# Moving one gathered row column per round of edge groups from Pool's indirect DMA to single-row copies issued by SP in product_edges

A Trainium2 kernel in raw Bass, reviewed for correctness before it was run.

## The reference

~~~python
import numpy as np
import jax
import jax.numpy as jnp
def _softmax(x, axis=-1):
    return jax.nn.softmax(x, axis=axis)
def _gelu(x):
    return jax.nn.gelu(x, approximate=True)
def _silu(x):
    return jax.nn.silu(x)
def _sigmoid(x):
    return jax.nn.sigmoid(x)
def _layernorm(x, axis=-1, eps=1e-05):
    m = jnp.mean(x, axis=axis, keepdims=True)
    v = jnp.var(x, axis=axis, keepdims=True)
    return (x - m) / jnp.sqrt(v + eps)
def _scatter_add(tgt, idx, src, axis=0):
    return tgt.at[idx].add(src)
def _segment_sum(src, seg, n):
    return jax.ops.segment_sum(src, seg, n)
kernel_name = 'mk_gnn_resnorm_d2_gnn_r8_2baa54'
def setup_inputs(seed: int=0):
    np.random.seed(seed)
    _w = jnp.asarray
    def _rec_inputs():
        import jax
        import jax.numpy as jnp
        _gk = jax.random.key(seed)
        x = -0.0003713 + 1 * jax.random.normal(jax.random.fold_in(_gk, 1), (12500, 128), jnp.float32)
        _s = jax.random.randint(jax.random.fold_in(_gk, 2), (200000,), 0, 12500, jnp.int32)
        _d = jax.random.randint(jax.random.fold_in(_gk, 3), (200000,), 0, 12500, jnp.int32)
        _loop = jnp.arange(12500, dtype=jnp.int32)
        src = jnp.concatenate([_s, _d, _loop])
        dst = jnp.concatenate([_d, _s, _loop])
        _o = jnp.argsort(dst, stable=True)
        src = src[_o]
        dst = dst[_o]
        edge_attr_4 = 0.00109026 + 0.999989 * jax.random.normal(jax.random.fold_in(_gk, 12), (412500, 4), jnp.float32)
        edge_attr_64 = 0.000103221 + 1.00003 * jax.random.normal(jax.random.fold_in(_gk, 13), (412500, 64), jnp.float32)
        node_vec1 = jax.random.uniform(jax.random.fold_in(_gk, 15), (12500, 1), jnp.float32, 0.0, 1)
        return (x, src, dst, edge_attr_4, edge_attr_64, node_vec1)
    x, src, dst, edge_attr_4, edge_attr_64, node_vec1 = _rec_inputs()
    def _L0_gnn_setup():
        import jax, jax.numpy as jnp
        import numpy as np
        N = 12500
        E = 200000
        D_IN = 128
        D_H = 128
        PROP_STEP = 2
        def _degree_norms(src, dst):
            ones = jnp.ones((src.shape[0],), dtype=jnp.float32)
            deg_out = jax.ops.segment_sum(ones, src, num_segments=N)
            deg_in = jax.ops.segment_sum(ones, dst, num_segments=N)
            dout = jnp.maximum(deg_out, 1.0) ** (-0.5)
            din = jnp.maximum(deg_in, 1.0) ** (-0.5)
            return (dout, din)
        def _gcn_conv(x, src, dst, dout, din, W, b):
            m = (x * dout[:, None])[src]
            agg = jax.ops.segment_sum(m, dst, num_segments=N)
            return agg * din[:, None] @ W + b
        key = jax.random.key(seed)
        k = jax.random.split(key, 6)
        in_feat = jax.random.normal(k[0], (N, D_IN), dtype=jnp.float32)
        edge_index = jax.random.randint(k[1], (2, E), 0, N, dtype=jnp.int64)
        s1 = 1.0 / np.sqrt(D_IN)
        s2 = 1.0 / np.sqrt(D_H)
        W1 = jax.random.normal(k[2], (D_IN, D_H), dtype=jnp.float32) * s1
        b1 = jnp.zeros((D_H,), dtype=jnp.float32)
        W2 = jax.random.normal(k[3], (D_H, D_H), dtype=jnp.float32) * s2
        b2 = jnp.zeros((D_H,), dtype=jnp.float32)
        return {'in_feat': in_feat, 'edge_index': edge_index, 'W1': W1, 'b1': b1, 'W2': W2, 'b2': b2}
    _L0_gnn_all = _L0_gnn_setup()
    _L0_gnn_in = {k: v for k, v in _L0_gnn_all.items() if k in ('W1', 'b1', 'W2', 'b2')}
    del _L0_gnn_all
    def _L1_gnn_setup():
        import jax, jax.numpy as jnp
        import numpy as np
        MUL = 32
        N_NODES = 6250
        N_EDGES = 100000
        NUM_NEIGHBORS = 16.0
        SQRT3 = 3.0 ** 0.5
        SILU_NORM = 1.679
        def split_irreps(x):
            x0 = x[..., :MUL]
            x1 = x[..., MUL:].reshape(x.shape[:-1] + (MUL, 3))
            return (x0, x1)
        def merge_irreps(x0, x1):
            return jnp.concatenate([x0, x1.reshape(x1.shape[:-2] + (MUL * 3,))], axis=-1)
        def fctp_scalar(x0, x1, a, W0, W1, fan_in):
            s = a / jnp.sqrt(jnp.asarray(fan_in, x0.dtype))
            o0 = x0 @ W0 * s
            o1 = jnp.einsum('nud,uw->nwd', x1, W1) * s[..., None]
            return (o0, o1)
        key = jax.random.key(seed)
        ks = jax.random.split(key, 17)
        inp = dict(node_input=jax.random.normal(ks[0], (N_NODES, 4 * MUL), jnp.float32), node_attr=jnp.ones((N_NODES, 1), jnp.float32), edge_src=jax.random.randint(ks[1], (N_EDGES,), 0, N_NODES), edge_dst=jax.random.randint(ks[2], (N_EDGES,), 0, N_NODES), edge_attr=jax.random.normal(ks[3], (N_EDGES, 4), jnp.float32), edge_scalars=jax.random.normal(ks[4], (N_EDGES, 64), jnp.float32))
        p = lambda k, sh: jax.random.normal(k, sh, jnp.float32)
        inp.update(W_sc0=p(ks[5], (MUL, MUL)), W_sc1=p(ks[6], (MUL, MUL)), W_l1_0=p(ks[7], (MUL, MUL)), W_l1_1=p(ks[8], (MUL, MUL)), W_fc1=p(ks[9], (64, 64)), W_fc2=p(ks[10], (64, 4 * MUL)), W_l2_A0=p(ks[11], (MUL, MUL)), W_l2_B0=p(ks[12], (MUL, MUL)), W_l2_C1=p(ks[13], (MUL, MUL)), W_l2_D1=p(ks[14], (MUL, MUL)), W_l3_A=p(ks[15], (MUL, 1)), W_l3_B=p(ks[16], (MUL, 1)))
        return inp
    _L1_gnn_all = _L1_gnn_setup()
    _L1_gnn_in = {k: v for k, v in _L1_gnn_all.items() if k in ('W_sc0', 'W_sc1', 'W_l1_0', 'W_l1_1', 'W_fc1', 'W_fc2', 'W_l2_A0', 'W_l2_B0', 'W_l2_C1', 'W_l2_D1', 'W_l3_A', 'W_l3_B')}
    del _L1_gnn_all
    return {'x': x, 'src': src, 'dst': dst, 'edge_attr_4': edge_attr_4, 'edge_attr_64': edge_attr_64, 'node_vec1': node_vec1, 'L0_gnn_W1': _L0_gnn_in['W1'], 'L0_gnn_b1': _L0_gnn_in['b1'], 'L0_gnn_W2': _L0_gnn_in['W2'], 'L0_gnn_b2': _L0_gnn_in['b2'], 'L1_gnn_W_sc0': _L1_gnn_in['W_sc0'], 'L1_gnn_W_sc1': _L1_gnn_in['W_sc1'], 'L1_gnn_W_l1_0': _L1_gnn_in['W_l1_0'], 'L1_gnn_W_l1_1': _L1_gnn_in['W_l1_1'], 'L1_gnn_W_fc1': _L1_gnn_in['W_fc1'], 'L1_gnn_W_fc2': _L1_gnn_in['W_fc2'], 'L1_gnn_W_l2_A0': _L1_gnn_in['W_l2_A0'], 'L1_gnn_W_l2_B0': _L1_gnn_in['W_l2_B0'], 'L1_gnn_W_l2_C1': _L1_gnn_in['W_l2_C1'], 'L1_gnn_W_l2_D1': _L1_gnn_in['W_l2_D1'], 'L1_gnn_W_l3_A': _L1_gnn_in['W_l3_A'], 'L1_gnn_W_l3_B': _L1_gnn_in['W_l3_B']}
def reference(x, src, dst, edge_attr_4, edge_attr_64, node_vec1, L0_gnn_W1, L0_gnn_b1, L0_gnn_W2, L0_gnn_b2, L1_gnn_W_sc0, L1_gnn_W_sc1, L1_gnn_W_l1_0, L1_gnn_W_l1_1, L1_gnn_W_fc1, L1_gnn_W_fc2, L1_gnn_W_l2_A0, L1_gnn_W_l2_B0, L1_gnn_W_l2_C1, L1_gnn_W_l2_D1, L1_gnn_W_l3_A, L1_gnn_W_l3_B):
    import jax
    import jax.numpy as jnp
    def _L0_gnn_ref(in_feat, edge_index, W1, b1, W2, b2):
        import jax, jax.numpy as jnp
        import numpy as np
        N = 12500
        E = 200000
        D_IN = 128
        D_H = 128
        PROP_STEP = 2
        def _degree_norms(src, dst):
            ones = jnp.ones((src.shape[0],), dtype=jnp.float32)
            deg_out = jax.ops.segment_sum(ones, src, num_segments=N)
            deg_in = jax.ops.segment_sum(ones, dst, num_segments=N)
            dout = jnp.maximum(deg_out, 1.0) ** (-0.5)
            din = jnp.maximum(deg_in, 1.0) ** (-0.5)
            return (dout, din)
        def _gcn_conv(x, src, dst, dout, din, W, b):
            m = (x * dout[:, None])[src]
            agg = jax.ops.segment_sum(m, dst, num_segments=N)
            return agg * din[:, None] @ W + b
        src, dst = (edge_index[0], edge_index[1])
        dout, din = _degree_norms(src, dst)
        h = _gcn_conv(in_feat, src, dst, dout, din, W1, b1)
        for _ in range(1, PROP_STEP):
            h = _gcn_conv(h, src, dst, dout, din, W2, b2)
        return h
    def _L1_gnn_ref(node_input, node_attr, edge_src, edge_dst, edge_attr, edge_scalars, W_sc0, W_sc1, W_l1_0, W_l1_1, W_fc1, W_fc2, W_l2_A0, W_l2_B0, W_l2_C1, W_l2_D1, W_l3_A, W_l3_B):
        import jax, jax.numpy as jnp
        import numpy as np
        MUL = 32
        N_NODES = 6250
        N_EDGES = 100000
        NUM_NEIGHBORS = 16.0
        SQRT3 = 3.0 ** 0.5
        SILU_NORM = 1.679
        def split_irreps(x):
            x0 = x[..., :MUL]
            x1 = x[..., MUL:].reshape(x.shape[:-1] + (MUL, 3))
            return (x0, x1)
        def merge_irreps(x0, x1):
            return jnp.concatenate([x0, x1.reshape(x1.shape[:-2] + (MUL * 3,))], axis=-1)
        def fctp_scalar(x0, x1, a, W0, W1, fan_in):
            s = a / jnp.sqrt(jnp.asarray(fan_in, x0.dtype))
            o0 = x0 @ W0 * s
            o1 = jnp.einsum('nud,uw->nwd', x1, W1) * s[..., None]
            return (o0, o1)
        n = node_input.shape[0]
        x0, x1 = split_irreps(node_input)
        h = SILU_NORM * jax.nn.silu(edge_scalars @ (W_fc1 / 8.0))
        weight = h @ (W_fc2 / 8.0)
        sc0, sc1 = fctp_scalar(x0, x1, node_attr, W_sc0, W_sc1, MUL)
        f0, f1 = fctp_scalar(x0, x1, node_attr, W_l1_0, W_l1_1, MUL)
        g0 = f0[edge_src]
        g1 = f1[edge_src]
        e0 = edge_attr[:, :1]
        e1 = edge_attr[:, 1:]
        wA, wC, wD, wB = (weight[:, :MUL], weight[:, MUL:2 * MUL], weight[:, 2 * MUL:3 * MUL], weight[:, 3 * MUL:])
        outA = wA * g0 * e0
        outB = wB * jnp.einsum('euk,ek->eu', g1, e1) / SQRT3
        outC = (wC * g0)[..., None] * e1[:, None, :]
        outD = wD[..., None] * g1 * e0[..., None]
        seg = lambda v: jax.ops.segment_sum(v, edge_dst, num_segments=n)
        inv = 1.0 / jnp.sqrt(jnp.asarray(NUM_NEIGHBORS, node_input.dtype))
        mA, mB, mC, mD = (seg(outA) * inv, seg(outB) * inv, seg(outC) * inv, seg(outD) * inv)
        s = node_attr / 8.0
        c0 = (mA @ W_l2_A0 + mB @ W_l2_B0) * s
        c1 = (jnp.einsum('nud,uw->nwd', mC, W_l2_C1) + jnp.einsum('nud,uw->nwd', mD, W_l2_D1)) * s[..., None]
        angle = 0.1 * (mA @ W_l3_A + mB @ W_l3_B) * s
        cos, sin = (jnp.cos(angle), jnp.sin(angle))
        return cos * merge_irreps(sc0, sc1) + sin * merge_irreps(c0, c1)
    edge_index = jnp.stack([src, dst])
    x = _layernorm(x + _L0_gnn_ref(x, edge_index, L0_gnn_W1, L0_gnn_b1, L0_gnn_W2, L0_gnn_b2), axis=-1)
    x = _layernorm(x + _L1_gnn_ref(x, node_vec1, src, dst, edge_attr_4, edge_attr_64, L1_gnn_W_sc0, L1_gnn_W_sc1, L1_gnn_W_l1_0, L1_gnn_W_l1_1, L1_gnn_W_fc1, L1_gnn_W_fc2, L1_gnn_W_l2_A0, L1_gnn_W_l2_B0, L1_gnn_W_l2_C1, L1_gnn_W_l2_D1, L1_gnn_W_l3_A, L1_gnn_W_l3_B), axis=-1)
    return x
_drawn_inputs = setup_inputs
def setup_inputs(seed=0):
    import zlib
    import numpy as np
    out = dict(_drawn_inputs(seed))
    spreads = {'L0_gnn_b1': (0.0, 0.1), 'L0_gnn_b2': (0.0, 0.1)}
    factors = {'edge_attr_4': 2.798,
     'edge_attr_64': 2.788,
     'L1_gnn_W_l1_0': 3.378,
     'L1_gnn_W_l1_1': 3.021,
     'L1_gnn_W_fc1': 2.822,
     'L1_gnn_W_fc2': 2.771,
     'L1_gnn_W_l2_A0': 7.547,
     'L1_gnn_W_l2_B0': 8.0,
     'L1_gnn_W_l2_C1': 4.421,
     'L1_gnn_W_l2_D1': 4.667,
     'L1_gnn_W_l3_A': 4.381,
     'L1_gnn_W_l3_B': 2.967,
     'L1_gnn_W_sc0': 5.346,
     'L1_gnn_W_sc1': 3.109}
    for name, (base, spread) in spreads.items():
        noise = np.random.default_rng([zlib.crc32(name.encode()), seed]).standard_normal(out[name].shape)
        drawn = base * np.exp(spread * noise) if base else spread * noise
        out[name] = jnp.asarray(drawn.astype(out[name].dtype))
    for name, factor in factors.items():
        out[name] = (out[name] * factor).astype(out[name].dtype)
    return out
~~~

## The kernel before

This version passed the check below.

Parts that the change does not touch are left out, as marked.

~~~python
from contextlib import ExitStack
import numpy as np
import concourse.bass as bass
from concourse import mybir
from concourse.alu_op_type import AluOpType as ALU
ACT = mybir.ActivationFunctionType
AX = mybir.AxisListType
F32 = mybir.dt.float32
BF16 = mybir.dt.bfloat16
I32 = mybir.dt.int32
I16 = mybir.dt.int16
F16 = mybir.dt.float16
U8 = mybir.dt.uint8
F32R = mybir.dt.float32r
P = 128
N = 12500
E = 412500
D = 128
MUL = 32
ES = 64
NB = -(-N // P)
TAIL = N - (NB - 1) * P
T = 8
GE = P * T
NG = -(-E // GE)
SLOTS = 8
FAR = 1 << 14
TC = -(-NG // P)
QB = 4
WIDE = P // 2
LAST = (NB + 1) * P - WIDE
NQ = (NB - 1) // QB
PEELED = 8
AHEAD = 4
assert PEELED % AHEAD == 0 and NQ % AHEAD == 0
EPS = 1e-5
HI = NB
OWN = 7
JG = NB // OWN
SLOT = 64
STEP = 4
COARSE = 32
FINE = 128
STEPS = -(-E // (STEP * COARSE)) * COARSE + 6 * COARSE
MC = -(-STEPS // (COARSE * P))
PAIRS = NB // 2
KEYS = 2 * HI
BATCH = 16
UNIT = 4
UNITS_OF = P // UNIT
UBANKS = 2
URING = 3
LAG = 2
STAGED = 4
MISS = 256
BLK = 2 * P
assert JG * OWN == NB and PAIRS * 2 == NB and E % STEP == 0 and P % BATCH == 0 and BATCH % UNIT == 0
PART = 10
SPAN = 2 * BLK
NSPAN = -(-PAIRS // 2)
HCH = 7
NHC = HI // HCH
XSLOTS = 2
ASLOTS = 3
USLOTS = 3
UNITS = (2, 2, 2, 1)
LEADING = -4096
PAIR = 2
NP = -(-NB // PAIR)
LAGGING = 3
ROUNDS = NG // SLOTS
INNER = ROUNDS - LAGGING
assert NHC * HCH == HI
K_MSG = 1.679 / 8.0 / 4.0 / 8.0
K_DOT = K_MSG / 3.0 ** 0.5
K_F = 1.0 / 32.0 ** 0.5
PI = float(np.pi)
SINE_END = 3.1415925
ROUND = 1.5 * 2.0 ** 23
TAU_A = 6.28125
TAU_B = float(np.float32(np.floor((2 * np.pi - TAU_A) * 2.0 ** 21) / 2.0 ** 21))
TAU_C = float(np.float32(2 * np.pi - TAU_A - TAU_B))
# ... lines 83 to 91 left out
def split_rounds(engine, body):
# ... lines 93 to 97 left out
    for s in range(SLOTS):
        body(LAGGING * SLOTS + s, s, LAGGING, 0)
    with engine.Fori(LAGGING + 1, ROUNDS) as r:
        for s in range(SLOTS):
            body(r * SLOTS + s, s, r, r - LAGGING)
# ... lines 103 to 134 left out
def later(g, n):
    return not isinstance(g, int) or g >= n
def worked_out(engine, reg, value):
    if isinstance(value, int):
        return value
# ... lines 140 to 153 left out
class Constants:
    def __init__(self, nc, ctx, c, w):
        self.c, self.w, self.n_loads = c, w, 0
        def sb(name, shape, dt=F32):
            return ctx.enter_context(nc.sbuf_tensor(name, shape, dt))
        def sem(name):
            c.past_semaphores.append(ctx.enter_context(nc.semaphore(name)))
# ... lines 161 to 251 left out
class BoundsTable:
    def __init__(self, nc, ctx, c, dst_groups, bounds_dram, base_dram):
        self.nc = nc
        self.c, self.dst_groups, self.bounds_dram, self.base_dram = c, dst_groups, bounds_dram, base_dram
        def sb(name, shape, dt=F32):
            return ctx.enter_context(nc.sbuf_tensor(name, shape, dt))
        def sem(name):
            c.past_semaphores.append(ctx.enter_context(nc.semaphore(name)))
# ... lines 260 to 270 left out
    def load(self, sp):
        for i, n in enumerate(self.counts):
            sp.dma_start(self.dst[0:n, i, :], self.dst_groups[P * i:P * i + n, :]).then_inc(self.landed, 16)
    def store(self, sp):
        c = self.c
# ... lines 276 to 283 left out
    def work_out(self, dve):
        dve.memset(self.least[:], 0)
        dve.memset(self.most[:], 0).then_inc(self.step, 1)
        dve.wait_ge(self.step, 1)
        dve.wait_ge(self.landed, 16 * TC)
        for i, n in enumerate(self.counts):
            dve.tensor_reduce(self.least[0:n, i:i + 1], self.dst[0:n, i, :], AX.X, ALU.min)
            last = dve.tensor_reduce(self.most[0:n, i:i + 1], self.dst[0:n, i, :], AX.X, ALU.max)
        last.then_inc(self.step, 1)
        dve.wait_ge(self.step, 2)
        dve.tensor_scalar(self.most_in[:], self.most[:], float(NB * P - 1), None, ALU.min).then_inc(self.step, 1)
        dve.tensor_copy(self.bounds[:, :, 0], self.least[:]).then_inc(self.step, 1)
        dve.tensor_copy(self.base[:], self.least[:]).then_inc(self.step, 1)
        dve.wait_ge(self.step, 3)
        dve.tensor_scalar(self.bounds[:, :, 1], self.most_in[:], 1.0, None, ALU.add).then_inc(self.step, 1)
def find_rows(nc, c, w, coarse, fine, dst_groups, node_vec, bounds_dram, base_dram, row_i, own):
    ctx = ExitStack()
    with ctx:
        def sem(n):
            c.past_semaphores.append(ctx.enter_context(nc.semaphore("w_" + n)))
            return c.past_semaphores[-1]
        near_landed = c.near_landed
        HALF = JG // 2
        consts = Constants(nc, ctx, c, w)
        bounds = BoundsTable(nc, ctx, c, dst_groups, bounds_dram, base_dram)
        def sb(n, shape, dt=F32):
            return ctx.enter_context(nc.sbuf_tensor("w_" + n, shape, dt))
        WP = JG * P
# ... lines 312 to 325 left out
        vec_turned = ctx.enter_context(nc.psum_tensor("w_vec_turned", [P, 512], F32))
        quads = ctx.enter_context(nc.psum_tensor("w_quads", [P, 512], F32))
# ... lines 328 to 330 left out
        with nc.Block() as block:
            @block.sync
            def _(sp):
                sp.dma_start(marks_i[:], coarse).then_inc(landed, 16)
                bounds.load(sp)
                sp.wait_ge(vec_cleared, 1)
                sp.dma_start(vec_rows[0:NB - 1, :],
                             node_vec[0:(NB - 1) * P, :].rearrange("(b p) e -> b (p e)", p=P)).then_inc(vec_landed, 16)
                sp.dma_start(vec_rows[NB - 1:NB, 0:TAIL],
                             node_vec[(NB - 1) * P:N, :].rearrange("(b p) e -> b (p e)", b=1)).then_inc(vec_landed, 16)
                consts.load(sp)
                bounds.store(sp)
# ... lines 343 to 354 left out
            def _(dve):
# ... lines 356 to 359 left out
                dve.tensor_copy(own[:], own_i[:].rearrange("p j k -> p (j k)"))
                dve.wait_ge(landed, 16)
                dve.tensor_copy(marks_f[:], marks_i[:]).then_inc(made, 1)
                dve.wait_ge(made, 1)
# ... lines 364 to 403 left out
def count_edges(nc, c, pairs_of_edges, row_i, own, degree_dram, degree_rows, a_dram):
    ctx = ExitStack()
    with ctx:
        def sb(n, shape, dt=F32):
            return ctx.enter_context(nc.sbuf_tensor("a_" + n, shape, dt))
        def sem(n):
            c.past_semaphores.append(ctx.enter_context(nc.semaphore("a_" + n)))
# ... lines 411 to 434 left out
        sums = [ctx.enter_context(nc.psum_tensor(f"a_sums{i}", [P, UNIT, 256], F32)) for i in range(URING)]
        over_d = ctx.enter_context(nc.psum_tensor("a_over_d", [P, 512], F32))
        turned = ctx.enter_context(nc.psum_tensor("a_turned", [P, 2, 2 * P], F32))
# ... lines 438 to 443 left out
        ALL = PAIRS * UNITS_OF
        LINKS = 2
# ... lines 446 to 603 left out
def norm_degrees(nc, c, edges, degree_rows):
    ctx = ExitStack()
    with ctx:
        def sb(n, shape, dt=F32):
            return ctx.enter_context(nc.sbuf_tensor("s_" + n, shape, dt))
        def sem(n):
            return ctx.enter_context(nc.semaphore("s_" + n))
# ... lines 611 to 621 left out
        counts = ctx.enter_context(nc.psum_tensor("s_counts", [P, 2, 512], F32))
        turned = ctx.enter_context(nc.psum_tensor("s_turned", [P, 512], F32))
# ... lines 624 to 626 left out
        LINKS = 3
# ... lines 628 to 631 left out
        with nc.Block() as block:
            @block.sync
            def _(sp):
                with groups(sp, "sp") as g:
                    sp.wait_ge(group_past, sp.snap(g + 1))
                    sp.dma_start(ends[:], edges[bass.ds(g, 1)].rearrange("a p e -> p (a e)")).then_inc(ends_landed, 16)
            @block.gpsimd
            def _(pool):
# ... lines 640 to 642 left out
            def _(dve):
# ... lines 644 to 648 left out
                with groups(dve, "dve") as g:
                    dve.wait_ge(ends_landed, dve.snap(g * 16 + 16))
                    dve.tensor_scalar(hi_i[:], ends[:], 7, None, ALU.arith_shift_right)
                    dve.tensor_scalar(lo_i[:], ends[:], P - 1, None, ALU.bitwise_and)
                    dve.tensor_scalar(far[:], ends[:, T:2 * T], float(FAR), float(4 * FAR), ALU.is_ge, ALU.mult
                                      ).then_inc(chain, 1)
                    dve.wait_ge(chain, dve.snap(g * LINKS + 1))
                    dve.tensor_scalar(hi[:].rearrange("p k t -> p (k t)"), hi_i[:], c.ok_far[:, 0:1], None, ALU.add
                                      ).then_inc(chain, 1)
                    dve.tensor_copy(lo[:].rearrange("p k t -> p (k t)"), lo_i[:])
                    dve.wait_ge(chain, dve.snap(g * LINKS + 2))
                    dve.tensor_tensor(hi[:], hi[:], far[:, None, :].to_broadcast([P, 2, T]), ALU.add).then_inc(chain, 1)
                    dve.wait_ge(chain, dve.snap(g * LINKS + 3))
                    for k in range(2):
                        dve.tensor_tensor(hot_lo[:, k], c.iota[:, None, 0:P].to_broadcast([P, T, P]),
# ... lines 664 to 666 left out
                    last.then_inc(hot_ready, 1)
                    dve.wait_ge(counts_ready, dve.snap(g + 1))
                    dve.tensor_tensor(degree[:], degree[:], counts[:, :, 0:HI], ALU.add).then_inc(group_past, 1)
                    dve.wait_ge(group_past, dve.snap(g + 2))
                dve.tensor_scalar(least[:], degree[:], 1.0, None, ALU.max).then_inc(done, 1)
                dve.wait_ge(root_ready, 1)
# ... lines 673 to 677 left out
            def _(pe):
                pe.transpose(turned[:, 0:NB], degree_rows[:], c.ident[0:NB, 0:NB]).then_inc(turned_ready, 1)
                with groups(pe, "pe") as g:
                    pe.wait_ge(hot_ready, pe.snap(g + 1))
                    for k in range(2):
                        for t in range(T):
# ... lines 684 to 690 left out
def convolve_counts(nc, c, name, table, a_dram, acc, scaled=None):
    ctx = ExitStack()
    with ctx:
        def sb(n, shape, dt=F32):
            return ctx.enter_context(nc.sbuf_tensor(f"{name}_{n}", shape, dt))
        def sem(n):
            return ctx.enter_context(nc.semaphore(f"{name}_{n}"))
# ... lines 698 to 702 left out
        sums = [ctx.enter_context(nc.psum_tensor(f"{name}_sums{i}", [P, SPAN], F32)) for i in range(2)]
# ... lines 704 to 710 left out
        by_own = flat[:, 0:NB * P].rearrange("p (j q k) -> p j k q", q=P, k=OWN)
        def rows(dram, i):
            full = HCH if i < NHC - 1 else HCH - 1
            r0 = i * HCH * P
# ... lines 715 to 868 left out
def convolve_rest(nc, c, name, table, edges, acc):
    ctx = ExitStack()
    with ctx:
        def sb(n, shape, dt=F32):
            return ctx.enter_context(nc.sbuf_tensor(f"{name}_{n}", shape, dt))
        def sem(n):
            return ctx.enter_context(nc.semaphore(f"{name}_{n}"))
# ... lines 876 to 881 left out
        sums = ctx.enter_context(nc.psum_tensor(f"{name}_sums", [P, 512], F32))
# ... lines 883 to 889 left out
        with nc.Block() as block:
            @block.sync
            def _(sp):
                with groups(sp, "sp") as g:
                    sp.wait_ge(group_past, sp.snap(g + 1))
                    sp.dma_start(ends[:], edges[bass.ds(g, 1)].rearrange("a p e -> p (a e)")).then_inc(ends_landed, 16)
            @block.gpsimd
            def _(pool):
                landed_reg = pool.alloc_register(f"{name}_pool_landed")
                with groups(pool, "pool") as g:
                    landed = worked_out(pool, landed_reg, g * 16 + 16)
                    pool.wait_ge(ends_landed, 16)
                    pool.wait_ge(ends_landed, landed)
                    for t in range(T):
                        pool.indirect_dma_start(
                            out=rows[:, t, :], out_offset=None, in_=table,
                            in_offset=bass.IndirectOffsetOnAxis(ap=ends[:, t:t + 1], axis=0),
                        ).then_inc(rows_landed, 16)
            @block.vector
            def _(dve):
# ... lines 910 to 915 left out
                with groups(dve, "dve") as g:
                    dve.wait_ge(ends_landed, dve.snap(g * 16 + 16))
                    dve.tensor_scalar(rel[:], ends[:, T:2 * T], c.base[:, bass.ds(g, 1)], c.ok_far[:, 0:1],
                                      ALU.subtract, ALU.add).then_inc(rel_ready, 1)
# ... lines 920 to 937 left out
            def _(pe):
# ... lines 939 to 941 left out
                with groups(pe, "pe") as g:
                    rows_due = pe.snap(g * (16 * T) + 16 * T)
                    pe.load([first, past], c.bounds[0:1, bass.ds(g * 2, 2)])
                    with pe.Fori(first, past, WIDE):
                        pe.wait_ge(rows_landed, rows_due)
                        pe.wait_ge(hot_ready, visits)
                        for t in range(T):
# ... lines 949 to 951 left out
def first_nodes(nc, c, acc, table):
    ctx = ExitStack()
    with ctx:
        agg = ctx.enter_context(nc.sbuf_tensor("n1_agg", [P, 2, QB, P], F32))
        bias = ctx.enter_context(nc.sbuf_tensor("n1_bias", [P, 2, QB, D], F32))
        out = ctx.enter_context(nc.sbuf_tensor("n1_out", [P, 2, QB, D], F32))
        prod = [ctx.enter_context(nc.psum_tensor(f"n1_prod{b}", [P, QB, D], F32)) for b in range(2)]
        agg_ready, prod_ready, bias_ready, made = [
            ctx.enter_context(nc.semaphore("n1_" + n)) for n in ("agg_ready", "prod_ready", "bias_ready", "made")]
        stored = [ctx.enter_context(nc.semaphore(f"n1_stored{i}")) for i in range(2)]
        with nc.Block() as block:
# ... lines 963 to 1004 left out
            def _(sp):
                def body(i, b, blocks):
                    sp.wait_ge(made, i + 1)
                    for p, s, rows in rows_of(table, i, blocks):
                        sp.dma_start(rows, out[p, b, s]).then_inc(stored[b], 16)
                node_steps(sp, body)
                for b in range(2):
# ... lines 1012 to 1015 left out
class Norm:
    def __init__(self, nc, ctx, name):
        sb = lambda n, shape: ctx.enter_context(nc.sbuf_tensor(name + n, shape, F32))
# ... lines 1019 to 1048 left out
    def invert_root(self, dve, i, b, blocks):
        dve.wait_ge(self.root_ready, i + 1)
        dve.reciprocal(self.rstd[:, b, 0:len(blocks)], self.root[:, b, 0:len(blocks)]).then_inc(self.rstd_ready, 1)
    def invert_and_shift(self, dve, i, b, blocks):
        self.invert_root(dve, i, b, blocks)
# ... lines 1054 to 1069 left out
def second_nodes(nc, c, x, acc, x1_dram, table, skip_dram):
    ctx = ExitStack()
    with ctx:
        def sb(n, shape):
            return ctx.enter_context(nc.sbuf_tensor("n2_" + n, shape, F32))
        def sem(n):
            return ctx.enter_context(nc.semaphore("n2_" + n))
# ... lines 1077 to 1084 left out
        prod = [ctx.enter_context(nc.psum_tensor(f"n2_prod{b}", [P, QB, D], F32)) for b in range(2)]
        turned = ctx.enter_context(nc.psum_tensor("n2_turned", [P, QB, P], F32))
        both = [ctx.enter_context(nc.psum_tensor(f"n2_both{b}", [P, QB, 2 * D], F32)) for b in range(2)]
# ... lines 1088 to 1094 left out
        with nc.Block() as block:
            @block.sync
            def _(sp):
                def load(i, slot, blocks):
                    if later(i, AHEAD):
                        sp.wait_ge(xb_ready, i - (AHEAD - 1))
                    for p, sl, rows in rows_of(x, i, blocks):
                        sp.dma_start(xin[p, slot, sl], rows).then_inc(tail if blocks[-1] < P else landed[slot], 16)
                def store_x1(i, slot, blocks):
                    b = slot % 2
                    sp.wait_ge(x1_ready, i + 1)
                    for p, sl, rows in rows_of(x1_dram, i, blocks):
                        sp.dma_start(rows, x1[p, b, sl]).then_inc(x1_stored[b], 16)
                def store_features(i, slot, blocks):
                    b = slot % 2
                    sp.wait_ge(feat_ready, i + 1)
                    for dram, cols in ((table, slice(0, D)), (skip_dram, slice(D, 2 * D))):
                        for p, sl, rows in rows_of(dram, i, blocks):
                            sp.dma_start(rows, feat[p, b, sl, cols]).then_inc(feat_stored[b], 16)
                staged_steps(sp, [load, None, None, None, store_x1, None, None, store_features], AHEAD)
                for b in range(2):
# ... lines 1116 to 1167 left out
            def _(pool):
                def add_bias(i, slot, blocks):
                    b = slot % 2
                    if blocks[-1] < P:
                        pool.wait_ge(tail, 16 * len(blocks))
                    else:
                        pool.wait_ge(landed[slot], (i - slot) * (16 // AHEAD) + 16)
                    if later(i, 2):
                        pool.wait_ge(y_ready, i - 1)
                    if blocks[-1] == P:
                        last = pool.tensor_tensor(xb[:, b], xin[:, slot], c.b2[:, None, :].to_broadcast([P, QB, D]),
                                                  ALU.add)
                    else:
                        for j, n in enumerate(blocks):
                            last = pool.tensor_tensor(xb[0:n, b, j], xin[0:n, slot, j], c.b2[0:n], ALU.add)
                    last.then_inc(xb_ready, 1)
                staged_steps(pool, [add_bias], AHEAD)
            @block.vector
            def _(dve):
                dve.memset(turned[:], 0.0)
                s.clear(dve)
                def residual(i, b, blocks):
                    dve.wait_ge(xb_ready, i + 1)
                    dve.wait_ge(prod_ready, i + 1)
                    if later(i, 2):
                        dve.wait_ge(x1_ready, i - 1)
                    for j, n in enumerate(blocks):
                        last = dve.scalar_tensor_tensor(y[0:n, b, j], prod[b][0:n, j, :],
                                                        c.din[0:n, bass.ds(i * QB + j, 1)], xb[0:n, b, j],
                                                        ALU.mult, ALU.add)
                    last.then_inc(y_ready, 1)
# ... lines 1199 to 1202 left out
                    s.invert_root(dve, i, b, blocks)
                    if later(i, 2):
                        dve.wait_ge(turned_ready, i - 1)
                        dve.wait_ge(x1_stored[b], (i - b) * 8)
                    s.apply(dve, y[:, b], x1[:, b], i, b, blocks).then_inc(x1_ready, 1)
                staged_steps(dve, [residual, normalise])
def product_edges(nc, c, table, edges, attr, scalars, acc, x1_dram, skip_dram, out_dram):
    ctx = ExitStack()
    with ctx:
        def sb(n, shape, dt=F32):
            return ctx.enter_context(nc.sbuf_tensor("t_" + n, shape, dt))
        def ps(n, shape=(P, 512)):
            return ctx.enter_context(nc.psum_tensor("t_" + n, list(shape), F32))
        def sem(n):
            return ctx.enter_context(nc.semaphore("t_" + n))
        W = D + 1
        ends = sb("ends", [P, SLOTS, 2 * T], I32)
        attrs = sb("attrs", [P, SLOTS, T, 4])
        scal = sb("scal", [P, SLOTS, T // 2 * P])
        rows = sb("rows", [P, SLOTS, T, D])
        hidden = sb("hidden", [P, T // 2 * P])
        cg = sb("cg", [P, T, MUL])
# ... lines 1225 to 1241 left out
        trig = sb("trig", [P, 2, PAIR])
        stats = sb("stats", [P, PAIR, 6])
        mean_var = sb("mean_var", [P, PAIR, 2])
        eps = sb("eps", [P, 1])
        done_by = sb("done_by", [P, INNER])
        in_time = sb("in_time", [P, 1])
        sums = ps("sums", (P, 2, 512))
        layer1 = ps("layer1")
        edge = ps("edge")
        e1 = edge[:, 0:3 * T].rearrange("p (t k) -> p t k", k=3)
        columns = edge[:, P:P + WIDE]
        in_bank = layer1[:, 0:PAIR * W].rearrange("p (j w) -> p j w", j=PAIR)
        weight = [ps(f"weight{i}", (P, T, 4 * MUL)) for i in range(2)]
        loaded = [sem(f"loaded{i}") for i in range(SLOTS)]
        rows_landed = [sem(f"rows_landed{i}") for i in range(SLOTS)]
        groups_past, cleared, rel_ready, hot_ready, sums_ready, sums_added = [
            sem(n) for n in ("groups_past", "cleared", "rel_ready", "hot_ready", "sums_ready", "sums_added")]
        layer1_ready, hidden_ready, weight_ready, msg_ready, chain_sem = [
            sem(n) for n in ("layer1_ready", "hidden_ready", "weight_ready", "msg_ready", "chain")]
        ad_ready = sem("ad_ready")
        nodes_landed, agg_ready, bank_ready, conv_ready, args_ready, trig_ready, y_ready, var_ready, root_ready, shift_ready = [
            sem(n) for n in ("nodes_landed", "agg_ready", "bank_ready", "conv_ready", "args_ready", "trig_ready", "y_ready",
# ... lines 1264 to 1266 left out
        ANGLES, MIXED = 8, 4
        REST = [P, TAIL]
        def node_rows(dram, i, blocks):
            if blocks[-1] == P:
                return [(slice(0, P), slice(0, PAIR),
                         dram[bass.ds(i * (PAIR * P), PAIR * P), :].rearrange("(s p) d -> p s d", p=P))]
            return [(slice(0, n), slice(j, j + 1),
                     dram[(i * PAIR + j) * P:(i * PAIR + j) * P + n, :].rearrange("(s p) d -> p s d", s=1))
                    for j, n in enumerate(blocks)]
        FULL = [P] * PAIR
        def last_steps(engine, label, body):
            start, nth = [engine.alloc_register(f"t_{label}_{n}") for n in ("start", "nth")]
            engine.wait_ge(early, 3)
            engine.load(start, c.first_step[0:1, 0:1])
            engine.reg_mov(nth, INNER)
            with engine.Fori(start, NP - 1) as i:
                body(engine.snap(i, min_val=0, max_val=NP - 2),
                     engine.snap(nth, min_val=INNER, max_val=INNER + NP - 2), FULL)
                engine.reg_add(nth, nth, 1)
            body(NP - 1, engine.snap(nth, min_val=INNER + 1, max_val=INNER + NP - 1), REST)
            return nth
        with nc.Block() as block:
            @block.sync
            def _(sp):
                past_reg, landed_reg = sp.alloc_register("t_sp_past"), sp.alloc_register("t_sp_landed")
                def load_nodes(i, n, blocks):
                    if later(n, 1):
                        sp.wait_ge(mixed, n * MIXED)
                    for dst, src in ((x1, x1_dram), (skip, skip_dram)):
                        parts = node_rows(src, i, blocks)
                        for p, sl, rows_ in parts:
                            sp.dma_start(dst[p, sl], rows_).then_inc(nodes_landed, 16 * PAIR // len(parts))
                def body(g, slot, r, i):
                    at = g * GE if not isinstance(g, int) else min(g * GE, E - GE)
                    if later(g, SLOTS):
                        past = worked_out(sp, past_reg, g - (SLOTS - 1))
                        landed = worked_out(sp, landed_reg, r * (16 * T))
                        sp.wait_ge(layer1_ready, past)
                    sp.dma_start(scal[:, slot], scalars[bass.ds(g, 1)].rearrange("a p e -> p (a e)")
                                 ).then_inc(loaded[slot], 16)
                    if later(g, SLOTS):
                        sp.wait_ge(groups_past, past)
                        sp.wait_ge(rows_landed[slot], landed)
                    sp.dma_start(ends[:, slot, :], edges[bass.ds(g, 1)].rearrange("a p e -> p (a e)")
                                 ).then_inc(loaded[slot], 16)
                    if later(g, SLOTS):
                        sp.wait_ge(msg_ready, past)
                    sp.dma_start(attrs[:, slot].rearrange("p t k -> p (t k)"),
                                 attr[bass.ds(at, GE), :].rearrange("(p t) e -> p (t e)", t=T)
                                 ).then_inc(loaded[slot], 16)
                    if i is not None and slot == 6:
                        load_nodes(i, i, FULL)
                split_rounds(sp, body)
                nth = last_steps(sp, "sp", load_nodes)
                sp.reg_mul(nth, nth, 32)
                sp.reg_add(nth, nth, 32)
                sp.wait_ge(out_stored, 32 * NP)
                sp.wait_ge(out_stored, nth)
            @block.gpsimd
            def _(pool):
                landed_reg, past_reg = pool.alloc_register("t_pool_landed"), pool.alloc_register("t_pool_past")
                def body(g, slot, r):
                    landed = worked_out(pool, landed_reg, r * 48 + 48)
                    past = worked_out(pool, past_reg, g - (SLOTS - 1))
                    pool.wait_ge(loaded[0], 48)
                    pool.wait_ge(loaded[slot], landed)
                    if later(g, SLOTS):
                        pool.wait_ge(msg_ready, past)
                    for t in range(T):
                        pool.indirect_dma_start(
                            out=rows[:, slot, t, :], out_offset=None, in_=table,
                            in_offset=bass.IndirectOffsetOnAxis(ap=ends[:, slot, t:t + 1], axis=0),
                        ).then_inc(rows_landed[slot], 16)
                split_groups(pool, body)
            @block.scalar
            def _(act):
# ... lines 1343 to 1356 left out
                def keep(n, blocks):
                    act.wait_ge(bank_ready, n + 1)
                    if later(n, 1):
                        act.wait_ge(y_ready, n)
                    for j, k in enumerate(blocks):
                        last = act.activation(conv[0:k, j], in_bank[0:k, j], ACT.Copy)
                    last.then_inc(conv_ready, 1)
# ... lines 1364 to 1369 left out
                def normalise(i, n, blocks):
# ... lines 1371 to 1379 left out
                    for p, sl, rows_ in parts:
                        act.dma_start(rows_, out[p, sl]).then_inc(out_stored, 32 // len(parts))
                def step(i, n, blocks):
                    keep(n, blocks)
# ... lines 1384 to 1468 left out
            def _(dve):
# ... lines 1470 to 1500 left out
                LINKS = 5
                flat = acc[:].rearrange("p k b n -> p k (b n)")
                def add_sums():
                    at = bass.ds(dve.snap(before, min_val=0, max_val=LAST), WIDE)
                    of = dve.snap(side_before, min_val=0, max_val=1)
                    dve.wait_ge(sums_ready, visits)
                    dve.wait_ge(sums_added, visits)
# ... lines 1508 to 1510 left out
                def messages(g, slot, r):
                    b = slot % 2
                    w = weight[b]
                    ad = w[:, :, 0:2 * MUL]
                    g0 = rows[:, slot, :, 0:MUL]
                    g1 = rows[:, slot, :, MUL:D].rearrange("p t (k u) -> p t k u", k=3)
                    base = g * LINKS
                    wide = [P, T, 3, MUL]
                    dve.wait_ge(loaded[slot], r * 48 + 48)
                    if later(g, 1):
                        dve.wait_ge(msg_ready, g)
                    dve.tensor_copy(e1, attrs[:, slot, :, 1:4]).then_inc(chain_sem, 1)
                    dve.wait_ge(rows_landed[slot], r * (16 * T) + 16 * T)
                    dve.wait_ge(ad_ready, g + 1)
                    dve.wait_ge(chain_sem, base + 1)
                    dve.tensor_tensor(ge[:], g1, e1[:, :, :, None].to_broadcast(wide), ALU.mult
                                      ).then_inc(chain_sem, 1)
                    dve.tensor_tensor(cg[:], w[:, :, 2 * MUL:3 * MUL], g0, ALU.mult).then_inc(chain_sem, 1)
                    dve.tensor_tensor(msg_ad[:, b, :, MUL:D].rearrange("p t (k u) -> p t k u", k=3),
# ... lines 1530 to 1542 left out
                def take_sums(i, n):
                    if later(n, 1):
                        dve.wait_ge(bank_ready, n)
                    dve.tensor_copy(agg[:], acc[:, :, bass.ds(i * PAIR, PAIR), :]).then_inc(agg_ready, 1)
                def take_angles(i, n):
                    def link(k, ins):
# ... lines 1549 to 1601 left out
                def body(g, slot, r, i):
# ... lines 1603 to 1623 left out
                    dve.sem_inc(groups_past, 1)
                    if i is not None and slot == 0:
                        dve.wait_ge(sums_added, visits)
                        take_sums(i, i)
                    if i is not None and slot == 2:
                        take_angles(i, i)
                    if i is not None and slot == 4:
                        mix_nodes(i, i, FULL)
                    if i is not None and slot == 6:
                        invert(i)
                split_rounds(dve, body)
                add_sums()
                dve.reg_add(visits, visits, 1)
                dve.wait_ge(cleared, 2)
                dve.wait_ge(sums_added, visits)
                last_steps(dve, "dve", step)
def gnn_kernel(nc, x, edges, pairs_of_edges, coarse, fine, dst_groups, attr, scalars, node_vec, w, out):
    def dram(name, shape, dt=F32):
        return nc.dram_tensor(name, shape, dt, kind="Internal").ap()
    bounds_dram = dram("bounds_dram", [TC * P, 2], I32)
    base_dram = dram("base_dram", [TC * P])
    degree_dram = dram("degree_dram", [NB * P])
    table_0, table_1, table_2 = (dram(f"table_{i}", [N, D]) for i in range(3))
    x1_dram = dram("x1_dram", [N, D])
    skip_dram = dram("skip_dram", [N, D])
    a_dram = [dram(f"a_dram_{i}", [PART, P, HI * BLK], U8) for i in range(-(-PAIRS // PART))]
    class Kept:
        pass
    ctx = ExitStack()
    with ctx:
        def sb(name, shape, dt=F32):
            return ctx.enter_context(nc.sbuf_tensor(name, shape, dt))
        c = Kept()
        c.past_semaphores = []
        c.near_landed = [ctx.enter_context(nc.semaphore(f"near_landed{j}")) for j in range(2)]
        c.staged_landed = [ctx.enter_context(nc.semaphore(f"staged_landed{j}")) for j in range(4)]
        c.counts_stored = [ctx.enter_context(nc.semaphore(f"counts_stored{j}")) for j in range(2)]
# ... lines 1661 to 1670 left out
        c.base = sb("c_base", [P, TC * P])
        c.node_vec = sb("c_node_vec", [P, NB])
        c.dout, c.din, c.dinout = sb("c_dout", [P, NB]), sb("c_din", [P, NB]), sb("c_dinout", [P, NB])
        c.ok, c.ok_far, c.out_degree = sb("c_ok", [P, 1]), sb("c_ok_far", [P, 1]), sb("c_out_degree", [P, HI])
        c.slow_groups = sb("c_slow_groups", [1, 1], I32)
        c.first_step = sb("c_first_step", [1, 1], I32)
        with nc.sbuf_tensor("row_i", [P, NB], I32) as row_i, nc.sbuf_tensor("own", [P, NB], F32) as own, \
                nc.sbuf_tensor("degree_rows", [NB, P], F32) as degree_rows:
            find_rows(nc, c, w, coarse, fine, dst_groups, node_vec, bounds_dram, base_dram, row_i, own)
            count_edges(nc, c, pairs_of_edges, row_i, own, degree_dram, degree_rows, a_dram)
            norm_degrees(nc, c, edges, degree_rows)
        with nc.sbuf_tensor("acc_0", [D, NB + 1, P], F32) as acc:
            convolve_counts(nc, c, "c1", x, a_dram, acc, table_0)
            convolve_rest(nc, c, "r1", table_0, edges, acc)
            first_nodes(nc, c, acc, table_1)
            convolve_counts(nc, c, "c2", table_1, a_dram, acc)
            convolve_rest(nc, c, "r2", table_1, edges, acc)
            second_nodes(nc, c, x, acc, x1_dram, table_2, skip_dram)
        with nc.sbuf_tensor("acc_2", [D, 2, NB + 1, P], F32) as acc:
            product_edges(nc, c, table_2, edges, attr, scalars, acc, x1_dram, skip_dram, out)
WEIGHTS = ["L0_gnn_W1", "L0_gnn_b1", "L0_gnn_W2", "L0_gnn_b2", "L1_gnn_W_sc0", "L1_gnn_W_sc1", "L1_gnn_W_l1_0",
           "L1_gnn_W_l1_1", "L1_gnn_W_fc1", "L1_gnn_W_fc2", "L1_gnn_W_l2_A0", "L1_gnn_W_l2_B0", "L1_gnn_W_l2_C1",
           "L1_gnn_W_l2_D1", "L1_gnn_W_l3_A", "L1_gnn_W_l3_B"]
def kernel(**inputs):
    import concourse.bacc as bacc
    from concourse.bass_utils import run_bass_kernel_spmd
    src, dst = np.asarray(inputs["src"]), np.asarray(inputs["dst"])
    full = (NG - 1) * GE
    repeated = full - (E - GE)
    src_groups = np.concatenate([src[:full], src[E - GE:]]).reshape(NG, P, T)
    far = np.full(repeated, FAR, dst.dtype)
    dst_groups = np.concatenate([dst[:full], far, dst[full:]]).reshape(NG, GE)
    edges = np.concatenate([src_groups, dst_groups.reshape(NG, P, T)], axis=2)
    padded = STEPS * STEP - E
    src_all = np.concatenate([src, np.zeros(padded, src.dtype)])
    dst_all = np.concatenate([dst, np.full(padded, FAR, dst.dtype)])
    pairs_of_edges = np.stack([src_all, dst_all], axis=1).reshape(STEPS, 2 * STEP)
    last_of_step = dst_all[STEP - 1::STEP]
    last_of_coarse = last_of_step[COARSE - 1::COARSE]
    coarse = np.concatenate([last_of_coarse, np.full(P * MC - len(last_of_coarse), FAR, dst.dtype)]).reshape(P, MC)
    fine = last_of_step.reshape(STEPS // COARSE, COARSE)
    nc = bacc.Bacc("TRN2", target_bir_lowering=False, num_devices=1)
    arrays = {}
    def given(name, a):
        a = np.ascontiguousarray(a)
        arrays[f"in_{name}"] = a
        return nc.dram_tensor(f"in_{name}", a.shape, mybir.dt.from_np(a.dtype), kind="ExternalInput").ap()
    x = given("x", inputs["x"])
    edges_d = given("edges", edges)
    pairs_d = given("pairs_of_edges", pairs_of_edges)
    coarse_d = given("coarse", coarse)
    fine_d = given("fine", fine)
    dst_d = given("dst_groups", dst_groups)
    attr = given("edge_attr_4", inputs["edge_attr_4"])
    scal = np.asarray(inputs["edge_attr_64"])
    by_group = np.concatenate([scal[:full], scal[E - GE:]]).reshape(NG, P, T // 2, 2, ES)
    scalars = given("edge_attr_64", by_group.transpose(0, 3, 4, 2, 1).reshape(NG, P, T // 2 * P))
    node_vec = given("node_vec1", inputs["node_vec1"])
    w = {name: given(name, inputs[name]) for name in WEIGHTS}
    out = nc.dram_tensor("out_0", [N, D], F32, kind="ExternalOutput").ap()
    gnn_kernel(nc, x, edges_d, pairs_d, coarse_d, fine_d, dst_d, attr, scalars, node_vec, w, out)
    result = run_bass_kernel_spmd(nc, [arrays], core_ids=[0])
    return result.results[0]["out_0"]
~~~

## The change

In `product_edges`, Pool issues eight indirect gathers per group of 1024 edges, and the change takes some of that work off its queue. For slot 0 of rounds 1 to 49, Pool gathers only seven of the eight columns. SP fetches the last column's 128 rows with one-row DMAs whose source row comes from registers loaded out of a small index row, `picks_of`. The copies are spread over slots 0 to 6 of the same round, and slot 7 fetches the indices for the next round. DVE waits for both kinds of landing before it forms the messages.

~~~diff
--- before.py
+++ after.py
@@ -69,8 +69,10 @@
 NP = -(-NB // PAIR)
 LAGGING = 3
 ROUNDS = NG // SLOTS
 INNER = ROUNDS - LAGGING
+PICKED = [range(P * k // 7, P * (k + 1) // 7) for k in range(7)]
+AT_ONCE = 4
 assert NHC * HCH == HI
 K_MSG = 1.679 / 8.0 / 4.0 / 8.0
 K_DOT = K_MSG / 3.0 ** 0.5
 K_F = 1.0 / 32.0 ** 0.5
@@ -1205,9 +1207,9 @@
                         dve.wait_ge(turned_ready, i - 1)
                         dve.wait_ge(x1_stored[b], (i - b) * 8)
                     s.apply(dve, y[:, b], x1[:, b], i, b, blocks).then_inc(x1_ready, 1)
                 staged_steps(dve, [residual, normalise])
-def product_edges(nc, c, table, edges, attr, scalars, acc, x1_dram, skip_dram, out_dram):
+def product_edges(nc, c, table, edges, picks, attr, scalars, acc, x1_dram, skip_dram, out_dram):
     ctx = ExitStack()
     with ctx:
         def sb(n, shape, dt=F32):
             return ctx.enter_context(nc.sbuf_tensor("t_" + n, shape, dt))
@@ -1244,8 +1246,9 @@
         mean_var = sb("mean_var", [P, PAIR, 2])
         eps = sb("eps", [P, 1])
         done_by = sb("done_by", [P, INNER])
         in_time = sb("in_time", [P, 1])
+        picks_of = sb("picks", [1, P], I32)
         sums = ps("sums", (P, 2, 512))
         layer1 = ps("layer1")
         edge = ps("edge")
         e1 = edge[:, 0:3 * T].rearrange("p (t k) -> p t k", k=3)
@@ -1253,8 +1256,10 @@
         in_bank = layer1[:, 0:PAIR * W].rearrange("p (j w) -> p j w", j=PAIR)
         weight = [ps(f"weight{i}", (P, T, 4 * MUL)) for i in range(2)]
         loaded = [sem(f"loaded{i}") for i in range(SLOTS)]
         rows_landed = [sem(f"rows_landed{i}") for i in range(SLOTS)]
+        picks_landed = sem("picks_landed")
+        picked_landed = [sem(f"picked_landed{k}") for k in range(len(PICKED))]
         groups_past, cleared, rel_ready, hot_ready, sums_ready, sums_added = [
             sem(n) for n in ("groups_past", "cleared", "rel_ready", "hot_ready", "sums_ready", "sums_added")]
         layer1_ready, hidden_ready, weight_ready, msg_ready, chain_sem = [
             sem(n) for n in ("layer1_ready", "hidden_ready", "weight_ready", "msg_ready", "chain")]
@@ -1273,8 +1278,14 @@
             return [(slice(0, n), slice(j, j + 1),
                      dram[(i * PAIR + j) * P:(i * PAIR + j) * P + n, :].rearrange("(s p) d -> p s d", s=1))
                     for j, n in enumerate(blocks)]
         FULL = [P] * PAIR
+        def picked(slot, r):
+            return slot == 0 and (not isinstance(r, int) or 1 <= r < ROUNDS)
+        def gathered(slot, r):
+            if slot > 0:
+                return r * (16 * T) + 16 * T
+            return r * (16 * (T - 1)) + 16 * T + (16 if isinstance(r, int) and r == ROUNDS else 0)
         def last_steps(engine, label, body):
             start, nth = [engine.alloc_register(f"t_{label}_{n}") for n in ("start", "nth")]
             engine.wait_ge(early, 3)
             engine.load(start, c.first_step[0:1, 0:1])
@@ -1288,8 +1299,23 @@
         with nc.Block() as block:
             @block.sync
             def _(sp):
                 past_reg, landed_reg = sp.alloc_register("t_sp_past"), sp.alloc_register("t_sp_landed")
+                picks_reg = sp.alloc_register("t_sp_picks")
+                some = [sp.alloc_register(f"t_sp_pick{i}") for i in range(AT_ONCE)]
+                def load_picks(r):
+                    sp.dma_start(picks_of[:], picks[bass.ds(r, 1), :]).then_inc(picks_landed, 16)
+                def pick_rows(slot, r):
+                    if slot == 0:
+                        sp.wait_ge(picks_landed, worked_out(sp, picks_reg, r * 16))
+                    if slot < len(PICKED):
+                        for k, p in enumerate(PICKED[slot]):
+                            if k % AT_ONCE == 0:
+                                few = min(AT_ONCE, PICKED[slot].stop - p)
+                                sp.load(some[0:few], picks_of[0:1, p:p + few])
+                            row = sp.snap(some[k % AT_ONCE], min_val=0, max_val=N - 1)
+                            sp.dma_start(rows[p:p + 1, 0, T - 1, :], table[bass.ds(row, 1), :]
+                                         ).then_inc(picked_landed[slot], 16)
                 def load_nodes(i, n, blocks):
                     if later(n, 1):
                         sp.wait_ge(mixed, n * MIXED)
                     for dst, src in ((x1, x1_dram), (skip, skip_dram)):
@@ -1299,9 +1325,9 @@
                 def body(g, slot, r, i):
                     at = g * GE if not isinstance(g, int) else min(g * GE, E - GE)
                     if later(g, SLOTS):
                         past = worked_out(sp, past_reg, g - (SLOTS - 1))
-                        landed = worked_out(sp, landed_reg, r * (16 * T))
+                        landed = worked_out(sp, landed_reg, gathered(slot, r - 1))
                         sp.wait_ge(layer1_ready, past)
                     sp.dma_start(scal[:, slot], scalars[bass.ds(g, 1)].rearrange("a p e -> p (a e)")
                                  ).then_inc(loaded[slot], 16)
                     if later(g, SLOTS):
@@ -1315,8 +1341,12 @@
                                  attr[bass.ds(at, GE), :].rearrange("(p t) e -> p (t e)", t=T)
                                  ).then_inc(loaded[slot], 16)
                     if i is not None and slot == 6:
                         load_nodes(i, i, FULL)
+                    if picked(0, r):
+                        pick_rows(slot, r)
+                    if slot == SLOTS - 1:
+                        load_picks(r + 1)
                 split_rounds(sp, body)
                 nth = last_steps(sp, "sp", load_nodes)
                 sp.reg_mul(nth, nth, 32)
                 sp.reg_add(nth, nth, 32)
@@ -1331,9 +1361,9 @@
                     pool.wait_ge(loaded[0], 48)
                     pool.wait_ge(loaded[slot], landed)
                     if later(g, SLOTS):
                         pool.wait_ge(msg_ready, past)
-                    for t in range(T):
+                    for t in range(T - 1 if picked(slot, r) else T):
                         pool.indirect_dma_start(
                             out=rows[:, slot, t, :], out_offset=None, in_=table,
                             in_offset=bass.IndirectOffsetOnAxis(ap=ends[:, slot, t:t + 1], axis=0),
                         ).then_inc(rows_landed[slot], 16)
@@ -1519,9 +1549,12 @@
                     dve.wait_ge(loaded[slot], r * 48 + 48)
                     if later(g, 1):
                         dve.wait_ge(msg_ready, g)
                     dve.tensor_copy(e1, attrs[:, slot, :, 1:4]).then_inc(chain_sem, 1)
-                    dve.wait_ge(rows_landed[slot], r * (16 * T) + 16 * T)
+                    dve.wait_ge(rows_landed[slot], gathered(slot, r))
+                    if picked(slot, r):
+                        for k, some in enumerate(PICKED):
+                            dve.wait_ge(picked_landed[k], r * (16 * len(some)))
                     dve.wait_ge(ad_ready, g + 1)
                     dve.wait_ge(chain_sem, base + 1)
                     dve.tensor_tensor(ge[:], g1, e1[:, :, :, None].to_broadcast(wide), ALU.mult
                                       ).then_inc(chain_sem, 1)
@@ -1636,9 +1669,9 @@
                 dve.reg_add(visits, visits, 1)
                 dve.wait_ge(cleared, 2)
                 dve.wait_ge(sums_added, visits)
                 last_steps(dve, "dve", step)
-def gnn_kernel(nc, x, edges, pairs_of_edges, coarse, fine, dst_groups, attr, scalars, node_vec, w, out):
+def gnn_kernel(nc, x, picks, edges, pairs_of_edges, coarse, fine, dst_groups, attr, scalars, node_vec, w, out):
     def dram(name, shape, dt=F32):
         return nc.dram_tensor(name, shape, dt, kind="Internal").ap()
     bounds_dram = dram("bounds_dram", [TC * P, 2], I32)
     base_dram = dram("base_dram", [TC * P])
@@ -1686,9 +1719,9 @@
             convolve_counts(nc, c, "c2", table_1, a_dram, acc)
             convolve_rest(nc, c, "r2", table_1, edges, acc)
             second_nodes(nc, c, x, acc, x1_dram, table_2, skip_dram)
         with nc.sbuf_tensor("acc_2", [D, 2, NB + 1, P], F32) as acc:
-            product_edges(nc, c, table_2, edges, attr, scalars, acc, x1_dram, skip_dram, out)
+            product_edges(nc, c, table_2, edges, picks, attr, scalars, acc, x1_dram, skip_dram, out)
 WEIGHTS = ["L0_gnn_W1", "L0_gnn_b1", "L0_gnn_W2", "L0_gnn_b2", "L1_gnn_W_sc0", "L1_gnn_W_sc1", "L1_gnn_W_l1_0",
            "L1_gnn_W_l1_1", "L1_gnn_W_fc1", "L1_gnn_W_fc2", "L1_gnn_W_l2_A0", "L1_gnn_W_l2_B0", "L1_gnn_W_l2_C1",
            "L1_gnn_W_l2_D1", "L1_gnn_W_l3_A", "L1_gnn_W_l3_B"]
 def kernel(**inputs):
@@ -1700,8 +1733,9 @@
     src_groups = np.concatenate([src[:full], src[E - GE:]]).reshape(NG, P, T)
     far = np.full(repeated, FAR, dst.dtype)
     dst_groups = np.concatenate([dst[:full], far, dst[full:]]).reshape(NG, GE)
     edges = np.concatenate([src_groups, dst_groups.reshape(NG, P, T)], axis=2)
+    picks = np.concatenate([src_groups[0:ROUNDS * SLOTS:SLOTS, :, T - 1], src_groups[:1, :, T - 1]])
     padded = STEPS * STEP - E
     src_all = np.concatenate([src, np.zeros(padded, src.dtype)])
     dst_all = np.concatenate([dst, np.full(padded, FAR, dst.dtype)])
     pairs_of_edges = np.stack([src_all, dst_all], axis=1).reshape(STEPS, 2 * STEP)
@@ -1716,8 +1750,9 @@
         arrays[f"in_{name}"] = a
         return nc.dram_tensor(f"in_{name}", a.shape, mybir.dt.from_np(a.dtype), kind="ExternalInput").ap()
     x = given("x", inputs["x"])
     edges_d = given("edges", edges)
+    picks_d = given("picks", picks)
     pairs_d = given("pairs_of_edges", pairs_of_edges)
     coarse_d = given("coarse", coarse)
     fine_d = given("fine", fine)
     dst_d = given("dst_groups", dst_groups)
@@ -1727,7 +1762,7 @@
     scalars = given("edge_attr_64", by_group.transpose(0, 3, 4, 2, 1).reshape(NG, P, T // 2 * P))
     node_vec = given("node_vec1", inputs["node_vec1"])
     w = {name: given(name, inputs[name]) for name in WEIGHTS}
     out = nc.dram_tensor("out_0", [N, D], F32, kind="ExternalOutput").ap()
-    gnn_kernel(nc, x, edges_d, pairs_d, coarse_d, fine_d, dst_d, attr, scalars, node_vec, w, out)
+    gnn_kernel(nc, x, picks_d, edges_d, pairs_d, coarse_d, fine_d, dst_d, attr, scalars, node_vec, w, out)
     result = run_bass_kernel_spmd(nc, [arrays], core_ids=[0])
     return result.results[0]["out_0"]
~~~

## The check

The check is the build for the chip, then a run in the instruction-level simulator with its race detector on. The run must end, and the outputs must be finite and agree with the reference within bounds. The ways it can end:

A. it passes
B. a data race: two accesses to the same memory (SBUF, PSUM or DRAM) that nothing orders, a PSUM bank conflict among them
C. a semaphore race: a wait that different increments can meet, or an increment or clear that is not ordered with a wait and can change what the wait sees
D. deadlock or hang: instructions wait on each other for ever, whether the build finds the cycle, the simulator stops, or the run times out
E. NaN or inf turns up in an output or on the way
F. wrong values: finite, but they differ from the reference by more than the check allows
G. a read of memory that was never written or still holds another tile's data, or an access out of bounds
H. the build refuses the kernel: no space, an operand or instruction that the hardware rules do not allow, or a check of the builder such as low-precision accumulation
I. the chip stops the program with an error

## The review, before the run

The constants are NG = 403, ROUNDS = 50, a tail of three groups (slots 0 to 2 with r = 50), T = 8 and INNER = 47.

**Counts on `rows_landed[0]`.** Round 0 adds 128, each of rounds 1 to 49 adds 112, and round 50 adds 128.
- `gathered(0, r)` gives 112r + 128 for r up to 49, which matches.
- For r = 50 it gives 5600 + 128 + 16 = 5744, and the true total is 128 + 49·112 + 128 = 5744.
- SP uses `gathered(slot, r - 1)`. In the tail this is 49·112 + 128 = 5616, the total after round 49.
- Slots above 0 reduce to the old formula.
- The integer and register cases of `r` agree if both splitters peel round 0 and the tail as integers. The visible use of `later(g, SLOTS)` suggests that they do.

**Counts on `picked_landed`.** The seven ranges have lengths 18, 18, 18, 19, 18, 18 and 19, and cover 0 to 127 once. After round r each semaphore stands at `r * (16 * len(some))`, exactly what DVE waits for. Round r+1 adds only after SP has seen `msg_ready` at 8r+1, which follows DVE's waits of round r. No later increment can stand in for a missing one. The largest value is 14896.

**Reuse of `rows[:, 0, T-1, :]`.** At slot 0 SP passes `sp.wait_ge(msg_ready, past)` with past = 8r−7, so DVE has finished reading group 8(r−1).
- The write in round 1 follows Pool's gather of round 0 through `sp.wait_ge(rows_landed[slot], landed)` at 128.
- Pool's t = 7 gather in round 50 follows `msg_ready` ≥ 393. DVE raises that only after waiting for the picks of round 49.
- The other seven gathers write different bytes, so they do not collide with the picks.

**`picks_of`.** There is one buffer. Row r+1 is requested at slot 7, after the last `sp.load` at slot 6 in SP's program order. SP waits for `r * 16` before the first load of the next round, and r DMAs have been issued by then. The write after read rests on the register load having finished before SP issues a later DMA. The row copies consume the loaded registers, so this holds by data dependence. No semaphore states it, so it is the ordering that deserves the least trust.

The last index load, row 50, has no waiter. Nothing reads or overwrites the buffer afterwards.

**Deadlock.** Messages of group 8r now need SP to reach slot 6 of round r. There `past` = 8r−1, so SP needs only groups up to 8r−2 from layer 1, messages and sums. `load_nodes(i)` sits before the picks in that slot and needs `mixed` from the previous round's slot 6. Both precede group 8r on DVE, and Pool's seven gathers do not depend on the picks. There is no cycle.

**Indices and shapes.** `picks` is [51, 128] int32. Rows 0 to 49 are `src_groups[8r, :, 7]`, and row 50 is padding for `load_picks(r + 1)` at r = 49. Source and destination of each copy are [1, 128] fp32. The declared row bound N−1 keeps `bass.ds(row, 1)` inside the table. `table` is complete before this phase begins.

**Never-written bytes.** All 128 partitions of the moved column are written each round before DVE reads them.

**Space and build rules.** `picks_of` takes 512 bytes per partition. SP gains five registers, and every round body that picks rows has 128 snaps. Each snap is short-lived and Bacc allocates registers, so this should fit. Unshown code leaves some doubt about register pressure and SBUF space. The multi-register load form is already used by `pe.load([first, past], ...)`.

**Numerics.** The same fp32 rows are copied and the arithmetic is unchanged.

Chances: A 0.68, B 0.09, C 0.04, D 0.06, E 0.01, F 0.02, G 0.02, H 0.07, I 0.01.

Forecast: A.

## The result

The version failed with a semaphore race.

~~~text
SemaphoreRace: The program ends on core 0 but no engine of the core is ordered after these semaphore increments. Wait for each on core 0 before the program ends (a plain Pool drain also waits for Pool's own DMAs):
  semaphore $241 t_picks_landed: SP (I-47063) (incremented it to 800)
~~~

## The repair

A later version passed the same check. Against the failing version:

~~~diff
--- before.py
+++ after.py
@@ -1341,18 +1341,19 @@
                                  attr[bass.ds(at, GE), :].rearrange("(p t) e -> p (t e)", t=T)
                                  ).then_inc(loaded[slot], 16)
                     if i is not None and slot == 6:
                         load_nodes(i, i, FULL)
                     if picked(0, r):
                         pick_rows(slot, r)
                     if slot == SLOTS - 1:
                         load_picks(r + 1)
                 split_rounds(sp, body)
+                sp.wait_ge(picks_landed, ROUNDS * 16)
                 nth = last_steps(sp, "sp", load_nodes)
                 sp.reg_mul(nth, nth, 32)
                 sp.reg_add(nth, nth, 32)
                 sp.wait_ge(out_stored, 32 * NP)
                 sp.wait_ge(out_stored, nth)
             @block.gpsimd
             def _(pool):
                 landed_reg, past_reg = pool.alloc_register("t_pool_landed"), pool.alloc_register("t_pool_past")
                 def body(g, slot, r):
~~~

## Why

The fault is an index load whose completion nobody waits for.

`load_picks(r)` issues `sp.dma_start(picks_of[:], picks[bass.ds(r, 1), :]).then_inc(picks_landed, 16)`. SP calls it under `if slot == SLOTS - 1:` as `load_picks(r + 1)`, with no other condition on the round.

There are 403 groups, and 403 // 8 gives `ROUNDS` = 50. Slot 7 therefore occurs once in each of rounds 0 to 49. The three groups left over use slots 0 to 2 and never reach it. That makes 50 loads, of rows 1 to 50, and 50 · 16 = 800 on `picks_landed`.

The only wait on this semaphore is in `pick_rows`: `sp.wait_ge(picks_landed, worked_out(sp, picks_reg, r * 16))`, at slot 0. The call is guarded by `if picked(0, r):`, which for a plain integer requires `1 <= r < ROUNDS`. The largest value waited for is 49 · 16 = 784, at the start of round 49.

At slot 7 of round 49, SP issues the load of row 50, which takes the semaphore from 784 to 800. Round 50 is a remainder round that picks nothing, so no wait for 800 follows. SP goes on to `last_steps` and ends after waiting for `out_stored`, a different semaphore. No other engine waits on `picks_landed`.

The message says exactly this: `t_picks_landed`, issued by SP, "incremented it to 800", with no engine of the core ordered after it when the program ends. The first 49 loads are covered, because the wait for 784 comes after them. This is case C because an increment is left outstanding with no wait ordered after it. The message does not report a wait met by the wrong increments.

Row 50 carries no data that the kernel uses. The host code appends `src_groups[:1, :, T - 1]` only so that `r + 1` = 50 is a legal row of `picks`. The load is a prefetch that runs one step past its last consumer.

The repair adds one line after `split_rounds(sp, body)`: `sp.wait_ge(picks_landed, ROUNDS * 16)`. `ROUNDS * 16` is 800, the total over all loads. SP cannot go past that line until the last load has landed, and everything SP does up to the end of the program follows it. This cures the missing order and does not merely hide it, since the program can no longer end with that DMA outstanding. The superfluous load itself remains.

The rest of the printed diff is context, so no other line takes part. In particular, these stayed as they were and the repaired version passed:
- the counts in `gathered`;
- the waits on `picked_landed`;
- the reuse of `picks_of` after `sp.load`.

Dropping the load in the last round would also remove the outstanding increment. Round 49 runs inside a `Fori` with a register for `r`, so that would need a guard or a peeled round (not run). The message asks for a wait before the program ends, so a wait at another place on SP, such as after `last_steps`, should serve as well (not run).

## On a chip

The code shows no harm to the output: the last load writes `picks_of`, which nothing reads afterwards, and SP still waits for every store counted on `out_stored`. The Trainium skill's page "DMA: Bandwidth & Descriptors" says that completion is not FIFO per issuing engine and that only the full semaphore count shows that data has landed, and no wait here asks for this load's full count of 800. Nothing shown says what a completion that arrives after the program's end would do on a chip.

## The review in hindsight

The review found the exact place and then closed it for the wrong reason: "The last index load, row 50, has no waiter. Nothing reads or overwrites the buffer afterwards." It assumed that an unwaited DMA matters only if some access conflicts with its bytes. It did not ask what orders the end of the program after the increment, and C got 0.04.

The code gave the answer before any run. The count of loads is 50 and the highest wait is 49 · 16 = 784 against a total of 800. The same SP block ends with `sp.wait_ge(out_stored, 32 * NP)` and `sp.wait_ge(out_stored, nth)`, so this phase does wait for its final stores before it finishes. The new semaphore has no such closing wait. The review counted totals against final waits for `rows_landed` and `picked_landed`, but gave no total for `picks_landed`.

The place it trusted least, the reuse of `picks_of` after the register loads, was not reported. It stayed unchanged in the version that passed. The other counts it worked out also stood unchanged in that version.

## What to carry to other kernels

For every semaphore that a DMA increments, compare the total of all increments with the largest value that any wait asks for; if the wait falls short, the last transfer may still be outstanding when the program ends, and unless something else orders the end after it (the message names a plain Pool drain for Pool's own DMAs), this check rejects that even when nobody uses the data. A prefetch of step r + 1 issued without a guard in every trip, the last consumer's own trip included, leaves one load too many after the last consumer. Either skip that load or wait for the full total before the engine finishes; the run above shows that the wait passes.
